# Splitting the normalised input into fp16 high and low parts during projection, and spreading the V-part preparation over four attention pipeline steps

A Trainium2 kernel in raw Bass, reviewed for correctness before it was run.

## The reference

~~~python
import numpy as np
import jax
import jax.numpy as jnp
def _softmax(x, axis=-1):
    return jax.nn.softmax(x, axis=axis)
def _gelu(x):
    return jax.nn.gelu(x, approximate=True)
def _silu(x):
    return jax.nn.silu(x)
def _sigmoid(x):
    return jax.nn.sigmoid(x)
def _layernorm(x, axis=-1, eps=1e-05):
    m = jnp.mean(x, axis=axis, keepdims=True)
    v = jnp.var(x, axis=axis, keepdims=True)
    return (x - m) / jnp.sqrt(v + eps)
def _scatter_add(tgt, idx, src, axis=0):
    return tgt.at[idx].add(src)
def _segment_sum(src, seg, n):
    return jax.ops.segment_sum(src, seg, n)
kernel_name = 'mk_prb_d1_jaxref_r4_87a0d9'
def setup_inputs(seed: int=0):
    np.random.seed(seed)
    _w = jnp.asarray
    def _L0_attn_setup():
        import jax, jax.numpy as jnp
        import numpy as np
        D_MODEL = 256
        NUM_HEADS = 16
        D_K = D_MODEL // NUM_HEADS
        MAX_LEN = 256
        BATCH = 8
        SEQ = 256
        key = jax.random.key(seed)
        ks = jax.random.split(key, 12)
        s = 0.02
        inp = {'x': jax.random.normal(ks[0], (BATCH, SEQ, D_MODEL), dtype=jnp.float32), 'Wq': jax.random.normal(ks[1], (D_MODEL, D_MODEL), dtype=jnp.float32) * s, 'bq': jnp.zeros((D_MODEL,), dtype=jnp.float32), 'Wk': jax.random.normal(ks[2], (D_MODEL, D_MODEL), dtype=jnp.float32) * s, 'bk': jnp.zeros((D_MODEL,), dtype=jnp.float32), 'Wv': jax.random.normal(ks[3], (D_MODEL, D_MODEL), dtype=jnp.float32) * s, 'bv': jnp.zeros((D_MODEL,), dtype=jnp.float32), 'Wo': jax.random.normal(ks[4], (D_MODEL, D_MODEL), dtype=jnp.float32) * s, 'bo': jnp.zeros((D_MODEL,), dtype=jnp.float32), 'relative_k': jax.random.normal(ks[5], (2 * MAX_LEN - 1, D_K), dtype=jnp.float32), 'relative_v': jax.random.normal(ks[6], (2 * MAX_LEN - 1, D_K), dtype=jnp.float32)}
        return inp
    _L0_attn_in = _L0_attn_setup()
    def _L0_ffn_setup():
        import jax, jax.numpy as jnp
        import numpy as np
        D_MODEL, D_FF, N_EXPERTS, TOP_K = (256, 512, 8, 2)
        B, S = (2, 512)
        key = jax.random.key(seed)
        ks = jax.random.split(key, 6)
        sd = 1.0 / np.sqrt(D_MODEL)
        sf = 1.0 / np.sqrt(D_FF)
        return {'x': jax.random.normal(ks[0], (B, S, D_MODEL), jnp.float32), 'router_w': jax.random.normal(ks[1], (N_EXPERTS, D_MODEL), jnp.float32) * sd, 'gate_w': jax.random.normal(ks[2], (N_EXPERTS, D_MODEL, D_FF), jnp.float32) * sd, 'gate_b': jnp.zeros((N_EXPERTS, D_FF), jnp.float32), 'up_w': jax.random.normal(ks[3], (N_EXPERTS, D_MODEL, D_FF), jnp.float32) * sd, 'up_b': jnp.zeros((N_EXPERTS, D_FF), jnp.float32), 'down_w': jax.random.normal(ks[4], (N_EXPERTS, D_FF, D_MODEL), jnp.float32) * sf, 'down_b': jnp.zeros((N_EXPERTS, D_MODEL), jnp.float32)}
    _L0_ffn_in = _L0_ffn_setup()
    _d = {'L0_attn_x': _L0_attn_in['x'], 'L0_attn_Wq': _L0_attn_in['Wq'], 'L0_attn_bq': _L0_attn_in['bq'], 'L0_attn_Wk': _L0_attn_in['Wk'], 'L0_attn_bk': _L0_attn_in['bk'], 'L0_attn_Wv': _L0_attn_in['Wv'], 'L0_attn_bv': _L0_attn_in['bv'], 'L0_attn_Wo': _L0_attn_in['Wo'], 'L0_attn_bo': _L0_attn_in['bo'], 'L0_attn_relative_k': _L0_attn_in['relative_k'], 'L0_attn_relative_v': _L0_attn_in['relative_v'], 'L0_ffn_router_w': _L0_ffn_in['router_w'], 'L0_ffn_gate_w': _L0_ffn_in['gate_w'], 'L0_ffn_gate_b': _L0_ffn_in['gate_b'], 'L0_ffn_up_w': _L0_ffn_in['up_w'], 'L0_ffn_up_b': _L0_ffn_in['up_b'], 'L0_ffn_down_w': _L0_ffn_in['down_w'], 'L0_ffn_down_b': _L0_ffn_in['down_b']}
    _x0 = _d['L0_attn_x']
    _d['L0_attn_x'] = jax.random.normal(jax.random.fold_in(jax.random.key(seed), 1), (2, 2048, 256), dtype=_x0.dtype)
    del _x0
    return _d
def reference(L0_attn_x, L0_attn_Wq, L0_attn_bq, L0_attn_Wk, L0_attn_bk, L0_attn_Wv, L0_attn_bv, L0_attn_Wo, L0_attn_bo, L0_attn_relative_k, L0_attn_relative_v, L0_ffn_router_w, L0_ffn_gate_w, L0_ffn_gate_b, L0_ffn_up_w, L0_ffn_up_b, L0_ffn_down_w, L0_ffn_down_b):
    def _L0_attn_ref(x, Wq, bq, Wk, bk, Wv, bv, Wo, bo, relative_k, relative_v):
        import jax, jax.numpy as jnp
        import numpy as np
        D_MODEL = 256
        NUM_HEADS = 16
        D_K = D_MODEL // NUM_HEADS
        MAX_LEN = 256
        BATCH = 8
        SEQ = 256
        B, L, D = x.shape
        H, dk = (NUM_HEADS, D_K)
        Q = (x @ Wq.T + bq).reshape(B, L, H, dk).transpose(0, 2, 1, 3)
        K = (x @ Wk.T + bk).reshape(B, L, H, dk).transpose(0, 2, 1, 3)
        V = (x @ Wv.T + bv).reshape(B, L, H, dk).transpose(0, 2, 1, 3)
        rel_pos = jnp.arange(L)[None, :] - jnp.arange(L)[:, None] + (MAX_LEN - 1)
        rel_k = relative_k[rel_pos]
        rel_v = relative_v[rel_pos]
        scale = 1.0 / np.sqrt(dk).astype(np.float32)
        scores = jnp.einsum('bhld,bhrd->bhlr', Q, K) * scale
        scores = scores + jnp.einsum('bhld,lrd->bhlr', Q, rel_k)
        attn = jax.nn.softmax(scores, axis=-1)
        out = jnp.einsum('bhlr,bhrd->bhld', attn, V)
        out = out + jnp.einsum('bhlr,lrd->bhld', attn, rel_v)
        out = out.transpose(0, 2, 1, 3).reshape(B, L, D)
        return out @ Wo.T + bo
    def _L0_ffn_ref(x, router_w, gate_w, gate_b, up_w, up_b, down_w, down_b):
        import jax, jax.numpy as jnp
        import numpy as np
        D_MODEL, D_FF, N_EXPERTS, TOP_K = (256, 512, 8, 2)
        B, S = (2, 512)
        b, s, d = x.shape
        xf = x.reshape(b * s, d)
        n = xf.shape[0]
        router_logits = xf @ router_w.T
        probs = jax.nn.softmax(router_logits, axis=-1)
        topv, topi = jax.lax.top_k(probs, TOP_K)
        mask = jnp.zeros_like(probs).at[jnp.arange(n)[:, None], topi].set(1.0)
        probs = probs * mask
        probs = probs / (probs.sum(axis=-1, keepdims=True) + 1e-09)
        g = jnp.einsum('nd,edf->nef', xf, gate_w) + gate_b
        u = jnp.einsum('nd,edf->nef', xf, up_w) + up_b
        h = jax.nn.silu(g) * u
        expert_out = jnp.einsum('nef,efd->ned', h, down_w) + down_b
        y = jnp.einsum('ne,ned->nd', probs, expert_out)
        return y.reshape(b, s, d)
    x = L0_attn_x
    xn = _layernorm(x, axis=-1)
    x = x + _L0_attn_ref(xn, L0_attn_Wq, L0_attn_bq, L0_attn_Wk, L0_attn_bk, L0_attn_Wv, L0_attn_bv, L0_attn_Wo, L0_attn_bo, L0_attn_relative_k, L0_attn_relative_v) + _L0_ffn_ref(xn, L0_ffn_router_w, L0_ffn_gate_w, L0_ffn_gate_b, L0_ffn_up_w, L0_ffn_up_b, L0_ffn_down_w, L0_ffn_down_b)
    return x
_drawn_inputs = setup_inputs
def setup_inputs(seed=0):
    import zlib
    import numpy as np
    out = dict(_drawn_inputs(seed))
    spreads = {'L0_attn_bq': (0.0, 0.419),
     'L0_attn_bk': (0.0, 0.8),
     'L0_attn_bv': (0.0, 0.287),
     'L0_attn_bo': (0.0, 0.1),
     'L0_ffn_gate_b': (0.0, 0.1),
     'L0_ffn_up_b': (0.0, 0.1),
     'L0_ffn_down_b': (0.0, 0.1)}
    factors = {'L0_attn_Wk': 8.0, 'L0_attn_Wv': 8.0}
    for name, (base, spread) in spreads.items():
        noise = np.random.default_rng([zlib.crc32(name.encode()), seed]).standard_normal(out[name].shape)
        drawn = base * np.exp(spread * noise) if base else spread * noise
        out[name] = jnp.asarray(drawn.astype(out[name].dtype))
    for name, factor in factors.items():
        out[name] = (out[name] * factor).astype(out[name].dtype)
    return out
~~~

## The kernel before

This version passed the check below.

Parts that the change does not touch are left out, as marked.

~~~python
import math
from contextlib import ExitStack
import concourse.bass as bass
from concourse import mybir
FP32 = mybir.dt.float32
BF16 = mybir.dt.bfloat16
FP16 = mybir.dt.float16
ALU = mybir.AluOpType
ACT = mybir.ActivationFunctionType
AX = mybir.AxisListType
P = 128
B, L, D, H, DK = 2, 2048, 256, 16, 16
MAXLEN = 256
TOK = B * L
BH = B * H
NB = L // P
KD = D // P
CH = 512
NCH = TOK // CH
TPC = CH // P
NE, F = 8, 512
FT = F // P
EPS = 1e-5
PARTS = 6 * DK
Q_PLANES = (0, 0, 1, 1, 0, 2)
K_PLANES = (0, 1, 0, 1, 2, 0)
M_LO, M_HI = -6, 2
WIN = (M_HI - M_LO + 1) * P
RELW = WIN + P
# ... lines 30 to 37 left out
GROUPS_BH = sum(rel_groups(c) for c in range(NB))
GROUPS_BEFORE = [sum(rel_groups(i) for i in range(c)) for c in range(NB)]
R_LO, R_HI = -6, 1
RVW = (R_HI - R_LO + 1) * P
PGROUPS = NB // 4
TGROUPS = PGROUPS + 2
# ... lines 44 to 52 left out
STEP = 2 * NB
UNITS = BH * NB
LAG_RSTORE, LAG_SKEW, LAG_S, LAG_E, LAG_PSTORE, LAG_UNSKEW, LAG_T, LAG_O = 1, 2, 3, 4, 5, 6, 7, 8
VC = DK + 2
PROB_SCALE_LN = 12 * math.log(2.0)
WEIGHTS = ("gate_w", "up_w", "down_w")
W_SCALE = 16.0
PEEL = 10
# ... lines 61 to 68 left out
EV = {e: [sum(evac_plan(i).count(e) for i in range(c)) for c in range(NB)] for e in ("act", "dve")}
EV_BH = {e: sum(evac_plan(c).count(e) for c in range(NB)) for e in ("act", "dve")}
# ... lines 71 to 82 left out
BANKS = 3
BANK_ITEMS = [item for k in range(PEEL + STEP + LAG_O) for item in bank_items(k)]
ITEM_INDEX = {item: i for i, item in enumerate(BANK_ITEMS)}
# ... lines 86 to 103 left out
def project(nc, hbm, keep):
    with ExitStack() as ctx:
        def sb(name, shape, dt=FP32):
            return ctx.enter_context(nc.sbuf_tensor(name, shape, dt))
        def sem(name):
            return ctx.enter_context(nc.semaphore(name))
        FULL = ((0, 0), (0, 1), (1, 0), (1, 1))
        NFULL = len(FULL)
# ... lines 112 to 124 left out
        moments = sb("moments", [P, 2, TPC, 2])
        eps = sb("eps", [P, 1])
        std = sb("std", [P, 2, TPC])
        rstd = sb("rstd", [P, 2, TPC])
        xn = sb("xn", [P, 2, TPC, D])
        xc = [sb(f"xc{i}", [P, KD, CH]) for i in range(2)]
        full = sb("full", [P, NFULL, CH])
        rest = sb("rest", [P, NFULL, CH])
        planes = sb("planes", [P, NFULL, 3, CH], BF16)
        psum = [ctx.enter_context(nc.psum_tensor(f"pa{i}", [P, CH], FP32)) for i in range(8)]
        xt_ps, qk_ps, v_ps, r_ps = psum[0:2], psum[2:4], psum[6:8], psum[4]
        s_x = [sem(f"a_x{i}") for i in range(2)]
        s_w = sem("a_weights")
# ... lines 138 to 142 left out
        s_mo = sem("a_moments")
        s_std = sem("a_std")
        s_rstd = sem("a_rstd")
        s_xn = sem("a_xn")
        s_xt = sem("a_xt")
        s_xc = sem("a_xc")
        s_xcw = [sem(f"a_xc_stored{i}") for i in range(2)]
        s_qk = sem("a_qk")
        s_f = sem("a_full")
        s_hi = sem("a_high")
        s_fr = sem("a_rest")
        s_mid = sem("a_middle")
        s_pl = sem("a_planes")
# ... lines 156 to 161 left out
        weights = 10
        def chunks(eng, step):
            for par in range(2):
                step(0, par, True, False)
# ... lines 166 to 171 left out
        def _(sp):
            def load_x(gg, par):
                g = gg * 2 + par
                sp.dma_start(xin[:, par, :, :], hbm["x"][bass.ds(g * CH, CH), :].rearrange(
# ... lines 176 to 178 left out
            for t, src in ((wq, hbm["wqT"]), (wk, hbm["wkT"]), (wv, hbm["wvT"]), (wr, hbm["router_wT"])):
                sp.dma_start(t[:, :, :], src.rearrange("(k p) n -> p k n", p=P)).then_inc(s_w, 16)
            for t, src in ((bq, hbm["bq"]), (bk, hbm["bk"])):
                sp.dma_start(t[:, :], src).then_inc(s_w, 16)
            sp.dma_start(bv[:, :], hbm["bv"].to_broadcast([P, D])).then_inc(s_w, 16)
            sp.dma_start(keep["rv"][:, :, :], hbm["rel_v"].rearrange("(n p) d -> p n d", p=P)).then_inc(s_w, 16)
            for i, end in enumerate(("rv_lo", "rv_hi")):
                sp.dma_start(keep[end][:, :], hbm["rel_v_ends"][i:i + 1, :].to_broadcast([P, DK])).then_inc(s_w, 16)
            sp.dma_start(rk[:, :], hbm["rel_kT"]).then_inc(s_rk, 16)
            def step(gg, par, first, last):
                g = gg * 2 + par
                if not last:
                    sp.wait_ge(s_xn, g + 1)
                    sp.nop(nofuse=True)
                    load_x(gg + 1, par)
                sp.wait_ge(s_xc, g + 1)
                sp.nop(nofuse=True)
                sp.dma_start(hbm["xT"][:, :, bass.ds(g * CH, CH)], xc[par][:, :, :]).then_inc(s_xcw[par], 16)
                for v, (kind, half) in enumerate(FULL):
                    sp.wait_ge(s_pl, g * NFULL + v + 1)
                    sp.nop(nofuse=True)
                    rows = hbm["planes"][kind, :, half * P:(half + 1) * P, bass.ds(g * CH, CH)]
                    sp.dma_start(rows.rearrange("r p n -> p r n"), planes[:, v, :, :]).then_inc(s_plw[v], 16)
            chunks(sp, step)
            sp.wait_ge(s_rkp, 4)
            sp.nop(nofuse=True)
            for s, plane in enumerate(K_PLANES):
                sp.dma_start(keep["rk_stack"][DK * s:DK * (s + 1), :], rk_parts[:, plane, :]).then_inc(s_rkd, 16)
            sp.wait_ge(s_rkd, 16 * len(K_PLANES))
            sp.nop(nofuse=True)
            for i in range(2):
                sp.wait_ge(s_xcw[i], 16 * NCH // 2)
                sp.nop(nofuse=True)
            for v in range(NFULL):
                sp.wait_ge(s_plw[v], 16 * NCH)
                sp.nop(nofuse=True)
        @block.gpsimd
        def _(pool):
            ident, upper = keep["ident"], keep["upper"]
            nc.gpsimd.memset(ident[:, :], 0.0).then_inc(s_pre, 1)
            nc.gpsimd.memset(upper[:, :], 1.0).then_inc(s_pre, 1)
            pool.wait_ge(s_pre, 2)
            nc.gpsimd.affine_select(out=ident[:, :], in_=ident[:, :], compare_op=ALU.not_equal,
                                    fill=1.0, base=0, pattern=[[-1, P]], channel_multiplier=1).then_inc(s_id, 1)
            nc.gpsimd.affine_select(out=upper[:, :], in_=upper[:, :], compare_op=ALU.is_ge,
                                    fill=0.0, base=0, pattern=[[1, P]], channel_multiplier=-1).then_inc(s_id, 1)
            with pool.Fori(0, NCH) as g:
                for v in range(NFULL):
                    pool.wait_ge(s_mid, g * NFULL + v + 1)
                    pool.nop(nofuse=True)
                    nc.gpsimd.tensor_tensor(planes[:, v, 2, :], rest[:, v, :], planes[:, v, 1, :],
                                            ALU.subtract).then_inc(s_pl, 1)
        @block.scalar
        def _(act):
            def deviations(gg, par):
                act.wait_ge(s_mo, (gg * 2 + par) * TPC + TPC)
                nc.scalar.activation(std[:, par, :], moments[:, par, :, 1], ACT.Sqrt,
                                     bias=eps[:, 0:1]).then_inc(s_std, 1)
            act.wait_ge(s_kb, 1)
            deviations(0, 0)
            act.wait_ge(s_kb, 2)
            def step(gg, par, first, last):
                g = gg * 2 + par
                if not (last and par):
                    deviations(*((gg, 1) if par == 0 else (gg + 1, 0)))
                def middle(v):
                    act.wait_ge(s_fr, g * NFULL + v + 1)
                    nc.scalar.copy(planes[:, v, 1, :], rest[:, v, :]).then_inc(s_mid, 1)
                for v, (kind, half) in enumerate(FULL):
                    act.wait_ge(s_qk, g * NFULL + v + 1)
                    if not (first and par == 0):
                        act.wait_ge(s_fr, (g - 1) * NFULL + v + 1)
                    bias, scale = (bq, 1.0) if kind == 0 else (kbias, DK ** -0.5)
                    nc.scalar.activation(full[:, v, :], qk_ps[half][:, :], ACT.Identity,
                                         bias=bias[:, half:half + 1], scale=scale).then_inc(s_f, 1)
                    if v >= 1:
                        middle(v - 1)
                middle(NFULL - 1)
            chunks(act, step)
        @block.vector
        def _(dve):
            nc.vector.memset(eps[:, :], EPS).then_inc(s_kb, 1)
            def normalise(gg, par):
                g = gg * 2 + par
                dve.wait_ge(s_x[par], gg * 16 + 16)
                for t in range(TPC):
                    nc.vector.bn_stats(stats[:, t, :], xin[:, par, t, :]).then_inc(s_st, 1)
# ... lines 266 to 272 left out
                for t in range(TPC):
                    ins = nc.vector.tensor_scalar(xn[:, par, t, :], xin[:, par, t, :], moments[:, par, t, 0:1],
                                                  rstd[:, par, t:t + 1], ALU.subtract, ALU.mult)
                ins.then_inc(s_xn, 1)
            normalise(0, 0)
            dve.wait_ge(s_w, 16 * weights)
            nc.vector.tensor_scalar(kbias[:, :], bk[:, :], DK ** -0.5, None, ALU.mult).then_inc(s_kb, 1)
            def step(gg, par, first, last):
                g = gg * 2 + par
                if not first:
                    dve.wait_ge(s_xcw[par], gg * 16)
                dve.wait_ge(s_xt, g + 1)
                for k in range(KD):
                    ins = nc.vector.tensor_copy(xc[par][:, k, :], xt_ps[k][:, :])
                ins.then_inc(s_xc, 1)
                if not (last and par):
                    normalise(*((gg, 1) if par == 0 else (gg + 1, 0)))
                for v in range(NFULL):
                    i = g * NFULL + v
                    dve.wait_ge(s_f, i + 1)
                    if not (first and par == 0):
                        dve.wait_ge(s_plw[v], g * 16)
                    nc.vector.tensor_copy(planes[:, v, 0, :], full[:, v, :]).then_inc(s_hi, 1)
                    dve.wait_ge(s_hi, i + 1)
                    nc.vector.tensor_tensor(rest[:, v, :], full[:, v, :], planes[:, v, 0, :],
                                            ALU.subtract).then_inc(s_fr, 1)
                for t in range(TPC):
                    if t % 2 == 0:
# ... lines 301 to 313 left out
            dve.wait_ge(s_rkp, 1)
            nc.vector.tensor_tensor(rk_rest[:, :], rk[:, :], rk_parts[:, 0, :], ALU.subtract).then_inc(s_rkp, 1)
            dve.wait_ge(s_rkp, 2)
            nc.vector.tensor_copy(rk_parts[:, 1, :], rk_rest[:, :]).then_inc(s_rkp, 1)
            dve.wait_ge(s_rkp, 3)
            nc.vector.tensor_tensor(rk_parts[:, 2, :], rk_rest[:, :], rk_parts[:, 1, :],
                                    ALU.subtract).then_inc(s_rkp, 1)
        @block.tensor
        def _(pe):
            pe.wait_ge(s_id, 2)
            pe.wait_ge(s_w, 16 * weights)
            def step(gg, par, first, last):
                g = gg * 2 + par
                start = first and par == 0
                pe.wait_ge(s_xn, g + 1)
                if not start:
                    pe.wait_ge(s_xc, g)
                for k in range(KD):
                    for t in range(TPC):
                        ins = nc.tensor.transpose(xt_ps[k][:, t * P:(t + 1) * P],
                                                  xn[:, par, t, k * P:(k + 1) * P], keep["ident"][:, :])
                ins.then_inc(s_xt, 1)
                pe.wait_ge(s_xc, g + 1)
                for v, (kind, half) in enumerate(FULL):
                    if not (start and v < 2):
# ... lines 339 to 360 left out
def attend(nc, hbm, keep):
    with ExitStack() as ctx:
        def sb(name, shape, dt=FP32):
            return ctx.enter_context(nc.sbuf_tensor(name, shape, dt))
        def sem(name):
            return ctx.enter_context(nc.semaphore(name))
        SLOTS_P, SLOTS_PT = 4, 2 * BANKS
        PROBW = RVW + P
        HALF = P // 2
# ... lines 370 to 397 left out
        psum = [ctx.enter_context(nc.psum_tensor(f"pb{i}", [P, CH], FP32)) for i in range(BANKS + 2)]
        score_ps, o_ps = psum[:BANKS], psum[BANKS:]
        t_ps = [ctx.enter_context(nc.psum_tensor(f"pt_ps{i}", [P, 2, CH], FP16)) for i in range(BANKS)]
# ... lines 401 to 431 left out
        def pipeline(eng, step):
# ... lines 433 to 437 left out
            for k in range(PEEL, STEP + LAG_O):
                step(UNITS // STEP - 1, k)
        def exists(it, k):
            return not isinstance(it, int) or 0 <= STEP * it + k < UNITS
        def uses(it, k, slots, inc=1):
            return it * (STEP // slots * inc) + (k // slots + 1) * inc
        def bank_of(kind, k, n):
            return score_ps[ITEM_INDEX[(kind, k, n)] % BANKS]
        def wait_bank(it, kind, k, n):
            i = ITEM_INDEX[(kind, k, n)] - BANKS
            while i >= 0 and not exists(it, BANK_ITEMS[i][1]):
                i -= BANKS
            if i >= 0:
# ... lines 451 to 453 left out
                else:
                    nc.tensor.wait_ge(s_ge, rel_group_index(it, u) + m + 1)
        def load_stacks(sp, it, head, planes=range(6)):
            b = head % 2
            for s in planes:
# ... lines 459 to 463 left out
        STK = 12 * 16
        @block.sync
        def _(sp):
            load_stacks(sp, 0, 0)
            def step(it, k):
# ... lines 469 to 511 left out
                if 4 <= k % NB < 10 and exists(it, (k // NB + 1) * NB):
                    head = k // NB + 1
                    if head >= 2 and k % NB == 4:
                        sp.wait_ge(s_s, it * (4 * STEP) + 4 * NB * (head - 1))
                        sp.nop(nofuse=True)
                    load_stacks(sp, it, head, [k % NB - 4])
            pipeline(sp, step)
        @block.gpsimd
        def _(pool):
# ... lines 521 to 530 left out
            nc.gpsimd.tensor_copy(rv_parts[:, :, 0, 1:], keep["rv"][:, :, :]).then_inc(s_rv, 1)
            pool.wait_ge(s_rv, 2)
            nc.gpsimd.tensor_tensor(rv_rest[:, :, :], keep["rv"][:, :, :], rv_parts[:, :, 0, 1:],
                                    ALU.subtract).then_inc(s_rv, 1)
            pool.wait_ge(s_rv, 3)
            nc.gpsimd.tensor_copy(rv_parts[:, :, 1, 1:], rv_rest[:, :, :]).then_inc(s_rv, 1)
            pool.wait_ge(s_rv, 4)
            nc.gpsimd.tensor_tensor(rv_parts[:, :, 2, 1:], rv_rest[:, :, :], rv_parts[:, :, 1, 1:],
                                    ALU.subtract).then_inc(s_rv, 1)
            def v_parts(it, head):
                v = keep["v"][:, it + head // 2, (head % 2) * NB:(head % 2 + 1) * NB, :]
                parts = v_head[head % 2]
                n = it * 6 + head * 3
                if head >= 1:
                    pool.wait_ge(s_pv, t_group_index(it, (head - 1) * NB) + 1)
                    pool.nop(nofuse=True)
                nc.gpsimd.tensor_copy(parts[:, :, 0, 1:1 + DK], v).then_inc(s_vp, 1)
                pool.wait_ge(s_vp, n + 1)
                pool.nop(nofuse=True)
                nc.gpsimd.tensor_tensor(v_rest[:, :, :], v, parts[:, :, 0, 1:1 + DK], ALU.subtract).then_inc(s_vp, 1)
                pool.wait_ge(s_vp, n + 2)
                pool.nop(nofuse=True)
                nc.gpsimd.tensor_copy(parts[:, :, 1, 1:1 + DK], v_rest[:, :, :]).then_inc(s_vp, 1)
                pool.wait_ge(s_vp, n + 3)
                nc.gpsimd.tensor_tensor(parts[:, :, 2, 1:1 + DK], v_rest[:, :, :], parts[:, :, 1, 1:1 + DK],
                                        ALU.subtract).then_inc(s_vh, 1)
            def output(it, k):
                c, head = k % NB, k // NB
                slot = k % 2
                total = o_sum[:, slot, :]
                ends = []
                if left_end(c):
                    ends.append((left_sum, row_sum, 0, ALU.subtract, keep["rv_lo"], o_lo))
                if right_end(c):
                    ends.append((right_sum, end_sum, 1 + DK, ALU.add, rv_step if ends else keep["rv_hi"], o_hi))
                links = [it * (6 * STEP) + 6 * k]
                def link(ins):
                    links[0] += 2 // len(ends)
                    ins.then_inc(s_o1, 2 // len(ends))
                    pool.wait_ge(s_o1, links[0])
                    pool.nop(nofuse=True)
                pool.wait_ge(s_os, it * STEP + k + 1)
                pool.nop(nofuse=True)
                res = total[:, 1:1 + DK]
                for end_total, of, col, op, values, out in ends:
# ... lines 576 to 578 left out
                                                 end_total[:, slot:slot + 1].to_broadcast([P, DK]), ALU.mult))
                    link(nc.gpsimd.tensor_tensor(out[:, slot, :], end_value[:, slot, :], res, ALU.add))
                    res = out[:, slot, :]
                nc.gpsimd.tensor_tensor(keep["v"][:, it + head // 2, (head % 2) * NB + c, :], res,
                                        inv_sum[:, slot:slot + 1].to_broadcast([P, DK]), ALU.mult).then_inc(s_o, 1)
            def step(it, k):
                if k % NB == 0 and exists(it, k):
                    v_parts(it, k // NB)
                if k >= LAG_O:
                    output(it, k - LAG_O)
                u = k - LAG_E
                if u >= 0 and exists(it, u):
                    pool.wait_ge(s_hi, it * STEP + u + 1)
                    nc.gpsimd.tensor_tensor(probs[u % SLOTS_P][:, 1, P:P + L], scores[u % SLOTS_P][:, :],
                                            probs[u % SLOTS_P][:, 0, P:P + L], ALU.subtract).then_inc(s_lo, 1)
            pipeline(pool, step)
        @block.tensor
        def _(pe):
            pe.sem_inc(s_pv, 1)
            pe.wait_ge(s_pad, pad_tensors)
            pe.wait_ge(s_rv, 5)
            def rel_group(it, k, n):
# ... lines 601 to 608 left out
            def score_bank(it, k, bank):
# ... lines 610 to 612 left out
                nc.tensor.matmul(ps[:, :], q_stack[head % 2][:, c * P:(c + 1) * P],
                                 k_stack[head % 2][:, bank * CH:(bank + 1) * CH], start=True, stop=True).then_inc(s_s, 1)
            def transposes(it, k, g):
                c = k % NB
# ... lines 617 to 630 left out
            def values(it, k, g):
# ... lines 632 to 635 left out
                if g == 0:
                    if c == 0:
                        pe.wait_ge(s_vh, it * 2 + head + 1)
                    if k >= 2:
                        pe.wait_ge(s_os, it * STEP + k - 1)
# ... lines 641 to 683 left out
        def evacuate(eng_name, eng, it, k, g):
# ... lines 685 to 692 left out
            copy = nc.scalar.copy if eng_name == "act" else nc.vector.tensor_copy
            copy(dst[:, :, 0:z], src[:, :, 0:z]).then_inc(s_ev[eng_name], 1)
        @block.scalar
        def _(act):
            act.wait_ge(s_pad, pad_tensors)
            def rel_evac(it, k, n):
# ... lines 699 to 701 left out
                w = min(CH, (blocks(k % NB) + 1) * P - n * CH)
                nc.scalar.copy(rel[k % 2][:, n * CH:n * CH + w], bank_of("rel", k, n)[:, 0:w]).then_inc(s_ge, 1)
            def exponentials(it, k):
                act.wait_ge(s_nm, it * STEP + k + 1)
# ... lines 706 to 802 left out
def mix(nc, hbm, keep):
    with ExitStack() as ctx:
        def sb(name, shape, dt=FP32):
            return ctx.enter_context(nc.sbuf_tensor(name, shape, dt))
        def sem(name):
            return ctx.enter_context(nc.semaphore(name))
        NT = TOK // P
        logits = keep["logits"]
        wo = sb("wo", [P, KD, D])
        bias9 = sb("bias9", [NE + 1, D])
        x_res = sb("x_res", [P, 2, D])
        attn_tile = [sb(f"attn_tile{i}", [P, H, DK]) for i in range(2)]
        gates_tile = [sb(f"gates_tile{i}", [P, NE + 1]) for i in range(2)]
        attn_t = [sb(f"attn_t{i}", [P, KD, P]) for i in range(2)]
        gates_t = [sb(f"gates_t{i}", [NE + 1, P]) for i in range(2)]
        x_stage = [sb(f"x_stage{i}", [P, KD, CH]) for i in range(2)]
        xh = sb("x_high", [P, KD, TOK], FP16)
        xl = sb("x_low", [P, KD, TOK], FP16)
        y = sb("y_sb", [P, NT, D])
        stage = {"gate_w": sb("gate_w", [P, KD, F]), "up_w": sb("up_w", [P, KD, F]),
                 "down_w": sb("down_w", [P, FT, D]), "gate_b": sb("gate_b", [P, FT]), "up_b": sb("up_b", [P, FT])}
        parts = [{w: [sb(f"{w}_{part}{i}", stage[w].shape, FP16) for part in ("high", "low")]
                  for w in WEIGHTS} for i in range(2)]
        gb = [sb(f"gate_bias{i}", [P, FT]) for i in range(2)]
# ... lines 827 to 829 left out
        hid = [sb(f"hidden{f}", [P, CH]) for f in range(FT)]
        hid_high = [sb(f"hidden_high{i}", [P, FT, CH], FP16) for i in range(2)]
        hid_low = [sb(f"hidden_low{i}", [P, FT, CH], FP16) for i in range(2)]
        peak = sb("peak", [P, NT, 1])
        prob = sb("prob", [P, NT, NE])
# ... lines 835 to 839 left out
        pick = sb("pick", [P, NT, NE])
        first = sb("first", [P, NT, 1])
        chosen = sb("chosen", [P, 2, NT, NE])
        gates = sb("gates", [P, NT, NE + 1])
        psum = [ctx.enter_context(nc.psum_tensor(f"pc{i}", [P, CH], FP32)) for i in range(8)]
        s_w = sem("c_weights")
        s_x = [sem(f"c_x{i}") for i in range(2)]
        s_xs = [sem(f"c_x_chunk{i}") for i in range(2)]
        s_xh = sem("c_x_high")
        s_xl = sem("c_x_low")
        s_ix = sem("c_index")
        s_r = sem("c_router")
        s_re = sem("c_router_exp")
        s_in = sem("c_tile_in")
        s_t = sem("c_tile_transposed")
        s_te = sem("c_tile_on_chip")
# ... lines 856 to 869 left out
        EW = 5 * 16
        NC = 2 * NCH
        def load_expert(sp, e):
            for w in WEIGHTS:
                sp.dma_start(stage[w][:, :, :], hbm[w][e, :, :].rearrange("(k p) n -> p k n", p=P)).then_inc(s_ew, 16)
            for b in ("gate_b", "up_b"):
                sp.dma_start(stage[b][:, :], hbm[b][e, :, :]).then_inc(s_ew, 16)
        def tiles(eng, step):
            for par in range(2):
                step(0, par, True)
            with eng.Fori(1, NT // 2) as tt:
                for par in range(2):
                    step(tt, par, False)
        def experts(eng, pair):
            with eng.Fori(0, NE // 2 - 1) as ee:
                pair(ee, False)
            pair(NE // 2 - 1, True)
        @block.sync
        def _(sp):
            sp.dma_start(wo[:, :, :], hbm["woT"].rearrange("(k p) n -> p k n", p=P)).then_inc(s_w, 16)
            sp.dma_start(bias9[0:NE, :], hbm["down_b"]).then_inc(s_w, 16)
            sp.dma_start(bias9[NE:NE + 1, :], hbm["bo"]).then_inc(s_w, 16)
            load_expert(sp, 0)
            for c in range(NCH):
                if c >= 2:
                    sp.wait_ge(s_xl, c - 1)
                    sp.nop(nofuse=True)
                sp.dma_start(x_stage[c % 2][:, :, :], hbm["xT"][:, :, c * CH:(c + 1) * CH]).then_inc(s_xs[c % 2], 16)
            def step(tt, par, first):
                if not first:
                    sp.wait_ge(s_y, tt * 2 + par - 1)
                    sp.nop(nofuse=True)
                sp.dma_start(x_res[:, par, :], hbm["x"][bass.ds(tt * (2 * P) + par * P, P), :]).then_inc(s_x[par], 16)
            tiles(sp, step)
            def pair(ee, last):
                for i in range(2):
                    if not (last and i):
                        sp.wait_ge(s_wl, (ee * 2 + i) * 4 + 4)
                        sp.nop(nofuse=True)
                        load_expert(sp, ee * 2 + i + 1)
            experts(sp, pair)
            for c in range(NCH):
                sp.wait_ge(s_ye, (NE - 1) * NT + (c + 1) * TPC + 1)
                sp.nop(nofuse=True)
                sp.dma_start(hbm["out"][c * CH:(c + 1) * CH, :].rearrange("(t p) d -> p t d", p=P),
                             y[:, c * TPC:(c + 1) * TPC, :]).then_inc(s_out, 16)
            sp.wait_ge(s_out, 16 * NCH)
            sp.nop(nofuse=True)
        @block.gpsimd
        def _(pool):
            nc.gpsimd.iota(index_i[:, :, :], pattern=[[0, NT], [1, NE]], base=-NE, channel_multiplier=0).then_inc(s_ix, 1)
            pool.wait_ge(s_ix, 1)
            nc.gpsimd.tensor_copy(index[:, :, :], index_i[:, :, :]).then_inc(s_ix, 1)
        @block.scalar
        def _(act):
            act.wait_ge(s_r, 2)
            nc.scalar.activation(prob[:, :, :], rest[:, :, :], ACT.Exp).then_inc(s_re, 1)
            def high_weights(e, i):
                act.wait_ge(s_ew, e * EW + EW)
                if not (isinstance(e, int) and e < 2):
                    act.wait_ge(s_d, (e - 1) * NT + 2 * TPC)
                    act.wait_ge(s_ye, (e - 1) * NT + 1)
                for w in WEIGHTS:
                    nc.scalar.activation(parts[i][w][0][:, :, :], stage[w][:, :, :], ACT.Copy,
                                         scale=W_SCALE).then_inc(s_wh, 1)
                nc.scalar.copy(gb[i][:, :], stage["gate_b"][:, :]).then_inc(s_wh, 1)
                nc.scalar.activation(ge[i][:, :], gates[:, :, e], ACT.Copy, scale=1.0 / W_SCALE).then_inc(s_wh, 1)
            for c in range(NCH):
                act.wait_ge(s_xs[c % 2], (c // 2 + 1) * 16)
                nc.scalar.copy(xh[:, :, c * CH:(c + 1) * CH], x_stage[c % 2][:, :, :]).then_inc(s_xh, 1)
            act.wait_ge(s_r, ROUTER_LINKS)
            high_weights(0, 0)
            with act.Fori(0, B) as b:
                with act.Fori(0, NB // 2) as cc:
                    for par in range(2):
                        n = b * NB + cc * 2 + par
                        act.wait_ge(s_te, n + 1)
                        nc.scalar.copy(attn_tile[par][:, :, :], keep["v"][:, :, n, :])
                        nc.scalar.copy(gates_tile[par][:, :], gates[:, n, :]).then_inc(s_in, 1)
            def pair(ee, last):
                def high(m):
                    j, f = m // FT, m % FT
# ... lines 952 to 971 left out
        def _(dve):
# ... lines 973 to 990 left out
            for r in range(2):
# ... lines 992 to 994 left out
                link(nc.vector.tensor_reduce(first[:, :, :], pick[:, :, :], axis=AX.X, op=ALU.min))
                link(nc.vector.tensor_tensor(chosen[:, r, :, :], index[:, :, :], first[:, :, :].to_broadcast(wide),
                                             ALU.is_equal))
                if r == 0:
# ... lines 999 to 1002 left out
            link(nc.vector.tensor_reduce(total[:, :, :], prob[:, :, :], axis=AX.X, op=ALU.add))
            link(nc.vector.tensor_scalar(total[:, :, :], total[:, :, :], 1e-9, None, ALU.add))
            link(nc.vector.reciprocal(total[:, :, :], total[:, :, :]))
            link(nc.vector.tensor_tensor(gates[:, :, 0:NE], prob[:, :, :], total[:, :, :].to_broadcast(wide), ALU.mult))
            link(nc.vector.memset(gates[:, :, NE:NE + 1], 1.0))
            assert links[0] == ROUTER_LINKS, links
            for c in range(NCH):
                dve.wait_ge(s_xh, c + 1)
                nc.vector.tensor_tensor(xl[:, :, c * CH:(c + 1) * CH], x_stage[c % 2][:, :, :],
                                        xh[:, :, c * CH:(c + 1) * CH], ALU.subtract).then_inc(s_xl, 1)
            def low_weights(e, i):
                dve.wait_ge(s_wh, e * 5 + 5)
                for w in WEIGHTS:
                    high, low = parts[i][w]
                    nc.vector.scalar_tensor_tensor(out=low[:, :, :], in0=stage[w][:, :, :], scalar=W_SCALE,
                                                   in1=high[:, :, :], op0=ALU.mult, op1=ALU.subtract).then_inc(s_wl, 1)
                nc.vector.tensor_scalar(ub[i][:, :], stage["up_b"][:, :], W_SCALE, None, ALU.mult).then_inc(s_wl, 1)
            low_weights(0, 0)
            def add_tile(tt, par):
# ... lines 1022 to 1024 left out
                nc.vector.tensor_tensor(y[:, n, :], psum[2 + par][:, 0:D], x_res[:, par, :], ALU.add).then_inc(s_y, 1)
            def tile(tt, par, first):
                n = tt * 2 + par
                dve.wait_ge(s_t, n + 1)
                if not first:
                    dve.wait_ge(s_p, n - 1)
                nc.vector.tensor_copy(attn_t[par][:, :, :], psum[par][:, 0:KD * P].rearrange("p (k l) -> p k l", k=KD))
                nc.vector.tensor_copy(gates_t[par][:, :], psum[par][0:NE + 1, KD * P:(KD + 1) * P]).then_inc(s_te, 1)
                if not (first and par == 0):
                    add_tile(*((tt, 0) if par else (tt - 1, 1)))
            tiles(dve, tile)
            add_tile(NT // 2 - 1, 1)
            dve.wait_ge(s_y, NT)
            def pair(ee, last):
                def low(m):
                    j, f = m // FT, m % FT
                    dve.wait_ge(s_hh, ee * (NC * FT) + m + 1)
                    nc.vector.scalar_tensor_tensor(out=hid_low[j % 2][:, f, :], in0=hid[f][:, :], scalar=1.0 / W_SCALE,
                                                   in1=hid_high[j % 2][:, f, :], op0=ALU.mult,
                                                   op1=ALU.subtract).then_inc(s_hl, 1)
                def add_down(j):
                    for t in range(TPC):
# ... lines 1047 to 1072 left out
        def _(pe):
            pe.sem_inc(s_d, 2 * TPC)
            pe.wait_ge(s_w, 48)
            def project_tile(tt, par, first):
                n = tt * 2 + par
                pe.wait_ge(s_te, n + 3)
# ... lines 1079 to 1082 left out
                nc.tensor.matmul(psum[2 + par][:, 0:D], gates_t[par][:, :], bias9[:, :], start=False,
                                 stop=True).then_inc(s_p, 1)
            def tile(tt, par, first):
                n = tt * 2 + par
                pe.wait_ge(s_in, n + 1)
                pe.wait_ge(s_te, n + 1)
                flat = attn_tile[par][:, :, :].rearrange("p h d -> p (h d)")
                for k in range(KD):
                    nc.tensor.transpose(psum[par][:, k * P:(k + 1) * P], flat[:, k * P:(k + 1) * P], keep["ident"][:, :])
                nc.tensor.transpose(psum[par][0:NE + 1, KD * P:(KD + 1) * P], gates_tile[par][:, :],
                                    keep["ident"][:, :]).then_inc(s_t, 1)
                if first and par == 0:
                    return
                if par:
                    project_tile(tt, 0, first)
                else:
                    project_tile(tt - 1, 1, False)
            tiles(pe, tile)
            project_tile(NT // 2 - 1, 1, False)
            pe.wait_ge(s_xl, NCH)
            pe.wait_ge(s_y, NT)
            def pair(ee, last):
                def down(j):
                    dw = parts[j // NCH]["down_w"]
                    for f in range(FT):
                        pe.wait_ge(s_hl, ee * (NC * FT) + j * FT + f + 1 + FT)
                        for t in range(TPC):
                            if f == 0:
                                pe.wait_ge(s_ye, ee * (NC * TPC) + max(j - 1, 0) * TPC + (t + 1 if j else 0) + 1)
                            cols = slice(t * P, (t + 1) * P)
                            for n, (a, z) in enumerate(((hid_high, 0), (hid_high, 1), (hid_low, 0))):
                                ins = nc.tensor.matmul(psum[4 + t][:, 0:D], a[j % 2][:, f, cols], dw[z][:, f, :],
                                                       start=(f == 0 and n == 0), stop=(f == FT - 1 and n == 2))
# ... lines 1116 to 1135 left out
ROUTER_LINKS = 2 + 4 + 11 + 7
def program(nc, hbm):
    with ExitStack() as ctx:
        def sb(name, shape, dt=FP32):
            return ctx.enter_context(nc.sbuf_tensor(name, shape, dt))
        keep = {
            "ident": sb("ident", [P, P]),
            "logits": sb("logits", [P, TOK // P, NE]),
            "v": sb("v_all", [P, H, B * NB, DK]),
        }
        hbm["xT"] = nc.dram_tensor("xT_scratch", (P, KD, TOK), FP32, kind="Internal").ap()
        hbm["planes"] = nc.dram_tensor("planes_scratch", (2, 3, D, TOK), BF16, kind="Internal").ap()
        hbm["rel_scratch"] = nc.dram_tensor("rel_scratch", (2, P, RELW), FP32, kind="Internal").ap()
        hbm["prob_scratch"] = nc.dram_tensor("prob_scratch", (2, P, 2, RVW + P), FP16, kind="Internal").ap()
        with ExitStack() as inner:
            def sbi(name, shape, dt=FP32):
                return inner.enter_context(nc.sbuf_tensor(name, shape, dt))
# ... lines 1153 to 1160 left out
def kernel(**inputs):
# ... lines 1162 to 1164 left out
    def a(name):
        return np.asarray(inputs[name])
    def rows(first, count):
        row = np.arange(count) + first + MAXLEN - 1
        return np.clip(np.where(row < 0, row + 2 * MAXLEN - 1, row), 0, 2 * MAXLEN - 2)
# ... lines 1170 to 1185 left out
    hbm = {n: nc.dram_tensor(f"in_{n}", v.shape, mybir.dt.from_np(v.dtype), kind="ExternalInput").ap()
           for n, v in arrays.items()}
    hbm["out"] = nc.dram_tensor("out", (TOK, D), FP32, kind="ExternalOutput").ap()
# ... lines 1189 to 1192 left out
~~~

## The change

The projection phase already has each transposed, normalised chunk on chip. It now also splits that chunk there into an fp16 high part (ScalarE) and an fp16 remainder (GpSimd), and stores both to an HBM scratch. The mixture phase then loads the two finished parts with one DMA each, so its fp32 staging buffers and per-chunk conversions disappear. In attention, the four dependent GpSimd operations that split a head's V are issued one per pipeline step, after that step's output and probability work, so they no longer hold up the pipeline at each head boundary.

~~~diff
--- before.py
+++ after.py
@@ -127,8 +127,10 @@
         std = sb("std", [P, 2, TPC])
         rstd = sb("rstd", [P, 2, TPC])
         xn = sb("xn", [P, 2, TPC, D])
         xc = [sb(f"xc{i}", [P, KD, CH]) for i in range(2)]
+        xh = [sb(f"xh{i}", [P, KD, CH], FP16) for i in range(2)]
+        xl = [sb(f"xl{i}", [P, KD, CH], FP16) for i in range(2)]
         full = sb("full", [P, NFULL, CH])
         rest = sb("rest", [P, NFULL, CH])
         planes = sb("planes", [P, NFULL, 3, CH], BF16)
         psum = [ctx.enter_context(nc.psum_tensor(f"pa{i}", [P, CH], FP32)) for i in range(8)]
@@ -145,9 +147,11 @@
         s_rstd = sem("a_rstd")
         s_xn = sem("a_xn")
         s_xt = sem("a_xt")
         s_xc = sem("a_xc")
-        s_xcw = [sem(f"a_xc_stored{i}") for i in range(2)]
+        s_xh = sem("a_x_high")
+        s_xl = sem("a_x_low")
+        s_xw = [sem(f"a_x_stored{i}") for i in range(2)]
         s_qk = sem("a_qk")
         s_f = sem("a_full")
         s_hi = sem("a_high")
         s_fr = sem("a_rest")
@@ -190,11 +194,13 @@
                 if not last:
                     sp.wait_ge(s_xn, g + 1)
                     sp.nop(nofuse=True)
                     load_x(gg + 1, par)
-                sp.wait_ge(s_xc, g + 1)
+                sp.wait_ge(s_xl, g + 1)
                 sp.nop(nofuse=True)
-                sp.dma_start(hbm["xT"][:, :, bass.ds(g * CH, CH)], xc[par][:, :, :]).then_inc(s_xcw[par], 16)
+                for part, src in enumerate((xh, xl)):
+                    sp.dma_start(hbm["x_parts"][part, :, :, bass.ds(g * CH, CH)],
+                                 src[par][:, :, :]).then_inc(s_xw[par], 16)
                 for v, (kind, half) in enumerate(FULL):
                     sp.wait_ge(s_pl, g * NFULL + v + 1)
                     sp.nop(nofuse=True)
                     rows = hbm["planes"][kind, :, half * P:(half + 1) * P, bass.ds(g * CH, CH)]
@@ -206,9 +212,9 @@
                 sp.dma_start(keep["rk_stack"][DK * s:DK * (s + 1), :], rk_parts[:, plane, :]).then_inc(s_rkd, 16)
             sp.wait_ge(s_rkd, 16 * len(K_PLANES))
             sp.nop(nofuse=True)
             for i in range(2):
-                sp.wait_ge(s_xcw[i], 16 * NCH // 2)
+                sp.wait_ge(s_xw[i], 2 * 16 * NCH // 2)
                 sp.nop(nofuse=True)
             for v in range(NFULL):
                 sp.wait_ge(s_plw[v], 16 * NCH)
                 sp.nop(nofuse=True)
@@ -221,14 +227,20 @@
             nc.gpsimd.affine_select(out=ident[:, :], in_=ident[:, :], compare_op=ALU.not_equal,
                                     fill=1.0, base=0, pattern=[[-1, P]], channel_multiplier=1).then_inc(s_id, 1)
             nc.gpsimd.affine_select(out=upper[:, :], in_=upper[:, :], compare_op=ALU.is_ge,
                                     fill=0.0, base=0, pattern=[[1, P]], channel_multiplier=-1).then_inc(s_id, 1)
-            with pool.Fori(0, NCH) as g:
+            def step(gg, par, first, last):
+                g = gg * 2 + par
+                pool.wait_ge(s_xh, g + 1)
+                pool.nop(nofuse=True)
+                nc.gpsimd.tensor_tensor(xl[par][:, :, :], xc[par][:, :, :], xh[par][:, :, :],
+                                        ALU.subtract).then_inc(s_xl, 1)
                 for v in range(NFULL):
                     pool.wait_ge(s_mid, g * NFULL + v + 1)
                     pool.nop(nofuse=True)
                     nc.gpsimd.tensor_tensor(planes[:, v, 2, :], rest[:, v, :], planes[:, v, 1, :],
                                             ALU.subtract).then_inc(s_pl, 1)
+            chunks(pool, step)
         @block.scalar
         def _(act):
             def deviations(gg, par):
                 act.wait_ge(s_mo, (gg * 2 + par) * TPC + TPC)
@@ -240,8 +252,12 @@
             def step(gg, par, first, last):
                 g = gg * 2 + par
                 if not (last and par):
                     deviations(*((gg, 1) if par == 0 else (gg + 1, 0)))
+                act.wait_ge(s_xc, g + 1)
+                if not first:
+                    act.wait_ge(s_xw[par], gg * 32)
+                nc.scalar.copy(xh[par][:, :, :], xc[par][:, :, :]).then_inc(s_xh, 1)
                 def middle(v):
                     act.wait_ge(s_fr, g * NFULL + v + 1)
                     nc.scalar.copy(planes[:, v, 1, :], rest[:, v, :]).then_inc(s_mid, 1)
                 for v, (kind, half) in enumerate(FULL):
@@ -279,9 +295,9 @@
             nc.vector.tensor_scalar(kbias[:, :], bk[:, :], DK ** -0.5, None, ALU.mult).then_inc(s_kb, 1)
             def step(gg, par, first, last):
                 g = gg * 2 + par
                 if not first:
-                    dve.wait_ge(s_xcw[par], gg * 16)
+                    dve.wait_ge(s_xl, g - 1)
                 dve.wait_ge(s_xt, g + 1)
                 for k in range(KD):
                     ins = nc.vector.tensor_copy(xc[par][:, k, :], xt_ps[k][:, :])
                 ins.then_inc(s_xc, 1)
@@ -536,25 +552,27 @@
             nc.gpsimd.tensor_copy(rv_parts[:, :, 1, 1:], rv_rest[:, :, :]).then_inc(s_rv, 1)
             pool.wait_ge(s_rv, 4)
             nc.gpsimd.tensor_tensor(rv_parts[:, :, 2, 1:], rv_rest[:, :, :], rv_parts[:, :, 1, 1:],
                                     ALU.subtract).then_inc(s_rv, 1)
-            def v_parts(it, head):
+            def v_part(it, head, stage):
                 v = keep["v"][:, it + head // 2, (head % 2) * NB:(head % 2 + 1) * NB, :]
                 parts = v_head[head % 2]
                 n = it * 6 + head * 3
-                if head >= 1:
+                if stage == 0 and head >= 1:
                     pool.wait_ge(s_pv, t_group_index(it, (head - 1) * NB) + 1)
                     pool.nop(nofuse=True)
-                nc.gpsimd.tensor_copy(parts[:, :, 0, 1:1 + DK], v).then_inc(s_vp, 1)
-                pool.wait_ge(s_vp, n + 1)
-                pool.nop(nofuse=True)
-                nc.gpsimd.tensor_tensor(v_rest[:, :, :], v, parts[:, :, 0, 1:1 + DK], ALU.subtract).then_inc(s_vp, 1)
-                pool.wait_ge(s_vp, n + 2)
-                pool.nop(nofuse=True)
-                nc.gpsimd.tensor_copy(parts[:, :, 1, 1:1 + DK], v_rest[:, :, :]).then_inc(s_vp, 1)
-                pool.wait_ge(s_vp, n + 3)
-                nc.gpsimd.tensor_tensor(parts[:, :, 2, 1:1 + DK], v_rest[:, :, :], parts[:, :, 1, 1:1 + DK],
-                                        ALU.subtract).then_inc(s_vh, 1)
+                if stage > 0:
+                    pool.wait_ge(s_vp, n + stage)
+                    pool.nop(nofuse=True)
+                if stage == 0:
+                    nc.gpsimd.tensor_copy(parts[:, :, 0, 1:1 + DK], v).then_inc(s_vp, 1)
+                if stage == 1:
+                    nc.gpsimd.tensor_tensor(v_rest[:, :, :], v, parts[:, :, 0, 1:1 + DK], ALU.subtract).then_inc(s_vp, 1)
+                if stage == 2:
+                    nc.gpsimd.tensor_copy(parts[:, :, 1, 1:1 + DK], v_rest[:, :, :]).then_inc(s_vp, 1)
+                if stage == 3:
+                    nc.gpsimd.tensor_tensor(parts[:, :, 2, 1:1 + DK], v_rest[:, :, :], parts[:, :, 1, 1:1 + DK],
+                                            ALU.subtract).then_inc(s_vh, 1)
             def output(it, k):
                 c, head = k % NB, k // NB
                 slot = k % 2
                 total = o_sum[:, slot, :]
@@ -581,17 +599,17 @@
                     res = out[:, slot, :]
                 nc.gpsimd.tensor_tensor(keep["v"][:, it + head // 2, (head % 2) * NB + c, :], res,
                                         inv_sum[:, slot:slot + 1].to_broadcast([P, DK]), ALU.mult).then_inc(s_o, 1)
             def step(it, k):
-                if k % NB == 0 and exists(it, k):
-                    v_parts(it, k // NB)
                 if k >= LAG_O:
                     output(it, k - LAG_O)
                 u = k - LAG_E
                 if u >= 0 and exists(it, u):
                     pool.wait_ge(s_hi, it * STEP + u + 1)
                     nc.gpsimd.tensor_tensor(probs[u % SLOTS_P][:, 1, P:P + L], scores[u % SLOTS_P][:, :],
                                             probs[u % SLOTS_P][:, 0, P:P + L], ALU.subtract).then_inc(s_lo, 1)
+                if k % NB < 4 and exists(it, k):
+                    v_part(it, k // NB, k % NB)
             pipeline(pool, step)
         @block.tensor
         def _(pe):
             pe.sem_inc(s_pv, 1)
@@ -814,9 +832,8 @@
         attn_tile = [sb(f"attn_tile{i}", [P, H, DK]) for i in range(2)]
         gates_tile = [sb(f"gates_tile{i}", [P, NE + 1]) for i in range(2)]
         attn_t = [sb(f"attn_t{i}", [P, KD, P]) for i in range(2)]
         gates_t = [sb(f"gates_t{i}", [NE + 1, P]) for i in range(2)]
-        x_stage = [sb(f"x_stage{i}", [P, KD, CH]) for i in range(2)]
         xh = sb("x_high", [P, KD, TOK], FP16)
         xl = sb("x_low", [P, KD, TOK], FP16)
         y = sb("y_sb", [P, NT, D])
         stage = {"gate_w": sb("gate_w", [P, KD, F]), "up_w": sb("up_w", [P, KD, F]),
@@ -843,11 +860,9 @@
         gates = sb("gates", [P, NT, NE + 1])
         psum = [ctx.enter_context(nc.psum_tensor(f"pc{i}", [P, CH], FP32)) for i in range(8)]
         s_w = sem("c_weights")
         s_x = [sem(f"c_x{i}") for i in range(2)]
-        s_xs = [sem(f"c_x_chunk{i}") for i in range(2)]
-        s_xh = sem("c_x_high")
-        s_xl = sem("c_x_low")
+        s_xp = sem("c_x_parts")
         s_ix = sem("c_index")
         s_r = sem("c_router")
         s_re = sem("c_router_exp")
         s_in = sem("c_tile_in")
@@ -889,13 +904,10 @@
             sp.dma_start(wo[:, :, :], hbm["woT"].rearrange("(k p) n -> p k n", p=P)).then_inc(s_w, 16)
             sp.dma_start(bias9[0:NE, :], hbm["down_b"]).then_inc(s_w, 16)
             sp.dma_start(bias9[NE:NE + 1, :], hbm["bo"]).then_inc(s_w, 16)
             load_expert(sp, 0)
-            for c in range(NCH):
-                if c >= 2:
-                    sp.wait_ge(s_xl, c - 1)
-                    sp.nop(nofuse=True)
-                sp.dma_start(x_stage[c % 2][:, :, :], hbm["xT"][:, :, c * CH:(c + 1) * CH]).then_inc(s_xs[c % 2], 16)
+            for part, dst in enumerate((xh, xl)):
+                sp.dma_start(dst[:, :, :], hbm["x_parts"][part, :, :, :]).then_inc(s_xp, 16)
             def step(tt, par, first):
                 if not first:
                     sp.wait_ge(s_y, tt * 2 + par - 1)
                     sp.nop(nofuse=True)
@@ -933,11 +945,8 @@
                     nc.scalar.activation(parts[i][w][0][:, :, :], stage[w][:, :, :], ACT.Copy,
                                          scale=W_SCALE).then_inc(s_wh, 1)
                 nc.scalar.copy(gb[i][:, :], stage["gate_b"][:, :]).then_inc(s_wh, 1)
                 nc.scalar.activation(ge[i][:, :], gates[:, :, e], ACT.Copy, scale=1.0 / W_SCALE).then_inc(s_wh, 1)
-            for c in range(NCH):
-                act.wait_ge(s_xs[c % 2], (c // 2 + 1) * 16)
-                nc.scalar.copy(xh[:, :, c * CH:(c + 1) * CH], x_stage[c % 2][:, :, :]).then_inc(s_xh, 1)
             act.wait_ge(s_r, ROUTER_LINKS)
             high_weights(0, 0)
             with act.Fori(0, B) as b:
                 with act.Fori(0, NB // 2) as cc:
@@ -1005,12 +1014,8 @@
             link(nc.vector.reciprocal(total[:, :, :], total[:, :, :]))
             link(nc.vector.tensor_tensor(gates[:, :, 0:NE], prob[:, :, :], total[:, :, :].to_broadcast(wide), ALU.mult))
             link(nc.vector.memset(gates[:, :, NE:NE + 1], 1.0))
             assert links[0] == ROUTER_LINKS, links
-            for c in range(NCH):
-                dve.wait_ge(s_xh, c + 1)
-                nc.vector.tensor_tensor(xl[:, :, c * CH:(c + 1) * CH], x_stage[c % 2][:, :, :],
-                                        xh[:, :, c * CH:(c + 1) * CH], ALU.subtract).then_inc(s_xl, 1)
             def low_weights(e, i):
                 dve.wait_ge(s_wh, e * 5 + 5)
                 for w in WEIGHTS:
                     high, low = parts[i][w]
@@ -1098,9 +1103,9 @@
                 else:
                     project_tile(tt - 1, 1, False)
             tiles(pe, tile)
             project_tile(NT // 2 - 1, 1, False)
-            pe.wait_ge(s_xl, NCH)
+            pe.wait_ge(s_xp, 32)
             pe.wait_ge(s_y, NT)
             def pair(ee, last):
                 def down(j):
                     dw = parts[j // NCH]["down_w"]
@@ -1142,9 +1147,9 @@
             "ident": sb("ident", [P, P]),
             "logits": sb("logits", [P, TOK // P, NE]),
             "v": sb("v_all", [P, H, B * NB, DK]),
         }
-        hbm["xT"] = nc.dram_tensor("xT_scratch", (P, KD, TOK), FP32, kind="Internal").ap()
+        hbm["x_parts"] = nc.dram_tensor("x_parts_scratch", (2, P, KD, TOK), FP16, kind="Internal").ap()
         hbm["planes"] = nc.dram_tensor("planes_scratch", (2, 3, D, TOK), BF16, kind="Internal").ap()
         hbm["rel_scratch"] = nc.dram_tensor("rel_scratch", (2, P, RELW), FP32, kind="Internal").ap()
         hbm["prob_scratch"] = nc.dram_tensor("prob_scratch", (2, P, 2, RVW + P), FP16, kind="Internal").ap()
         with ExitStack() as inner:
~~~

## The check

The check is the build for the chip, then a run in the instruction-level simulator with its race detector on. The run must end, and the outputs must be finite and agree with the reference within bounds. The ways it can end:

A. it passes
B. a data race: two accesses to the same memory (SBUF, PSUM or DRAM) that nothing orders, a PSUM bank conflict among them
C. a semaphore race: a wait that different increments can meet, or an increment or clear that is not ordered with a wait and can change what the wait sees
D. deadlock or hang: instructions wait on each other for ever, whether the build finds the cycle, the simulator stops, or the run times out
E. NaN or inf turns up in an output or on the way
F. wrong values: finite, but they differ from the reference by more than the check allows
G. a read of memory that was never written or still holds another tile's data, or an access out of bounds
H. the build refuses the kernel: no space, an operand or instruction that the hardware rules do not allow, or a check of the builder such as low-precision accumulation
I. the chip stops the program with an error

## The review, before the run

**`xc` reuse in projection.** DVE rewrites `xc[par]` for chunk g. The earlier readers are PE, ScalarE (`xh`) and GpSimd (`xl`), all of chunk g-2.
- `dve.wait_ge(s_xl, g - 1)` covers GpSimd. It covers ScalarE too, because GpSimd waits on `s_xh` before the subtract that increments `s_xl`.
- `dve.wait_ge(s_xt, g + 1)` covers PE. The transposes of chunk g follow all PE matmuls of chunk g-1 and earlier in program order.
- The store no longer reads `xc`, so dropping its wait is right.

**`xh` and `xl` reuse.** ScalarE waits `s_xw[par] >= gg * 32` before rewriting `xh[par]`. Each trip makes two stores of 16 on that semaphore, so gg earlier trips give exactly 32·gg. The current trip's stores need `s_xl >= g + 1`, which needs this very copy, so no later increment can fill the count. GpSimd writes `xl[par]` only after `s_xh >= g + 1`, so it inherits the same wait. SP stores both parts after `s_xl >= g + 1`, which implies the `xh` copy as well.

**Final counts.** NCH is 8, so each parity gets 4 trips × 32 = 128. The tail waits `2 * 16 * NCH // 2` = 128. The scratch is therefore complete before a later phase reads it.

**Deadlock in projection.**
- ScalarE step g first runs `deviations` for chunk g+1. It needs DVE's moments from DVE step g, which come after the `xc` copy.
- That normalisation needs the x load for chunk g+1. SP issues it at step g-1, ahead of its new `s_xl` wait.
- DVE step g's new `s_xl` wait asks only for GpSimd's chunk g-2. ScalarE step g's new `s_xw` wait asks only for the stores of chunk g-2. Every edge goes to earlier work or to work placed first in the same step.
- GpSimd now uses `chunks`, with the same trip order as the other engines.

**V parts in attention.**
- Head h runs stages 0 to 3 at steps 16h to 16h+3. `n = it * 6 + head * 3` equals three times the global head, and stage s waits `n + s`. Head 2 in the loop gives `(it+1)*6`, so the next trip lines up.
- PEEL is 10, so head 0 finishes its four stages in the prologue. On the last trip `exists` stops k = 32 and above.
- `output` overwrites `keep["v"]` for unit 16h only at step 16h+8, while V is last read at 16h+1.
- `v_head` reuse keeps its `s_pv` wait at stage 0, before all four writes.
- `v_rest` for head h is rewritten after an `s_os` wait on a unit of head h-1, and that unit's values had waited for `s_vh`.
- The Trainium skill's GPSIMD Engine Reference says consecutive Pool instructions are no barrier between cores. Each dependent stage still waits on `s_vp`.

**The later `s_vh`.** This deserves the least trust. PE waits for it in `values` of unit 16h, around step 16h+7 or later. GpSimd reaches stage 3 at step 16h+3, needing `s_os` for unit 16h-5 and `s_hi` for unit 16h-1. Both precede PE's wait, so there is no cycle.

**Mixture phase.** Two loads increment `s_xp`, and `pe.wait_ge(s_xp, 32)` is the full total, placed before any expert matmul. The Trainium skill's DMA page says that only the full count shows the data has landed. The removed DVE and ScalarE waits carried nothing else: `s_r`, `s_wh`, `s_wl` and `s_y` still order gates, weights and y. SP's other loads already started the phase without waiting.

**Layout and dtype.** The scratch is (2, P, KD, TOK) fp16, the same order as `xc`. The DMAs do not cast, as the sync queue requires. GpSimd fp32 minus fp16 to fp16 already occurs in the `probs` split.

**Numerics.** The rounding and the subtraction are the same as before, done earlier.

**Space.** Projection gains 8 KiB per partition on roughly 110 to 120 KiB. Mixture loses 8 KiB.

**Not visible.** The omitted lines could still name `xT`, `x_stage` or a removed semaphore, but every use in view was converted.

A 91%, B 3%, C 1%, D 2%, E 0.5%, F 1%, G 0.5%, H 1%, I 0%

Forecast: A

## The result

The version passed the check.

## Why

The version passed, so the build, the race detector and the bounds found nothing. No run with a part left out is shown. What follows is counted from the printed lines, and the slips named are not run.

**`xc[par]`.** DVE rewrites it for chunk g after `dve.wait_ge(s_xl, g - 1)`, which means GpSimd has finished chunk g-2. GpSimd's subtract itself waited on `s_xh`, so ScalarE's copy from `xc` is covered too. `dve.wait_ge(s_xt, g + 1)` covers PE, whose transposes of chunk g come after its work on earlier chunks. With `g - 2` in the first wait, the order would rest on DVE's `s_plw` waits in step g-1, since SP issues the plane stores of chunk g-2 after its own `s_xl` wait for that chunk.

**`xh[par]` and `xl[par]`.** Two stores per trip now add 16 each to `s_xw[par]`, and ScalarE waits for `gg * 32`. At gg = 1 that is the whole of the first trip. The second trip's stores wait on `s_xl`, which depends on the copy that ScalarE is about to make, so they cannot supply the count early. Had the old `gg * 16` stayed, the wait at gg = 1 could by itself be met by increments from either store before both had finished.

**End of projection.** Each parity makes 4 trips, so 4 × 32 = 128, and `2 * 16 * NCH // 2` is 128. The former `16 * NCH // 2` is 64; ScalarE's wait for 96 before the last copies means that count is already reached when SP gets there, so it would not wait for the last trip's two stores.

**No cycle in projection.** SP issues the x load of chunk g+1 in step g-1, before its new `s_xl` wait. DVE's `xc` copy of chunk g precedes the normalisation of chunk g+1, for which ScalarE's `deviations` waits. Except at the last chunk, which has no `deviations` before it, the new `s_xc` wait on ScalarE therefore asks for a copy that DVE has already passed.

**V parts.** Head h runs its four stages at steps 16h to 16h+3, and each stage s after stage 0 waits for `n + s`. Three increments of `s_vp` per head match `n = it * 6 + head * 3`; head 2 gives it·6 + 6, the base of the next trip. The original values are last read by stage 1, while `output` overwrites unit 16h at step 16h+8. Stage 2 has by then waited for stage 1 through `s_vp`.

**The later `s_vh`.** In GpSimd's order, stage 3 follows the output of unit 16h-5 and the split of unit 16h-1. In PE's order the wait `pe.wait_ge(s_vh, it * 2 + head + 1)` stands at the values of unit 16h. GpSimd's own waits up to stage 3 are only on earlier units, and the run ended, so PE's wait was met.

**Mixture phase.** `pe.wait_ge(s_xp, 32)` is the total of two loads of 16. A wait of 16 could have been met by increments of either.

**Space and numerics.** Four new fp16 buffers of 2 KiB add 8 KiB per partition to projection; mixture drops two fp32 buffers of 4 KiB. The same fp32 value is rounded and subtracted as before, only earlier and with the subtraction on GpSimd.

The evidence does not isolate any single wait. The exact step of PE's `values` calls and the producer of `s_os` lie in left-out lines. Whether the change is faster is not shown.

## On a chip

The pass leaves timing open: GpSimd's new subtract has two SBUF inputs, and by the Trainium skill's SBUF page GpSimd shares its SBUF ports with VectorE, so the two may block each other during projection. How much time that costs or the removed conversions save is not run; this rests on that page and the code.

## The review in hindsight

The forecast was right. The deciding steps were recounting `s_xw` as 32 per trip, with no later store able to fill the count, and following `xc` through `s_xl` back to `s_xh`, which closes two readers with one wait. Placing stage 3 of the V split against PE's `s_vh` wait by unit number closed the new deadlock risk in attention.

Two small inaccuracies did not affect the result. "before all four writes" is loose if read as four writes of `v_head`: stages 0, 2 and 3 write `v_head`, while stage 1 writes `v_rest`. The figure "roughly 110 to 120 KiB" for projection cannot be derived from the printed declarations, since several are left out; only the added 8 KiB can.

## What to carry to other kernels

When one transfer becomes two on the same semaphore, recount every wait on it, in the loop and at the tail, and check that no later increment can stand in for an earlier one. When a buffer gets new readers, find for each one a wait that the next writer performs; one wait may cover two readers if the second reader waited for the first. When a dependent sequence is spread over pipeline steps, place its last step against the consumer's wait by unit number, and its last read against the next overwrite.
